# A change to a kernel

A Trainium2 kernel in raw Bass. Each change is traced through the code before it is run; then its result is given, and at the end why.

## The inputs

From the reference program:

~~~python
kernel_name = 'mk_vit_tower_d2_tok_img1024_r4_8de3d7'
~~~

The reference program's inputs, by name, type and shape:

~~~text
x: float32 [128, 3, 128, 128]
L0_tok_pixel_masks: float32 [4, 1, 168, 168]
L0_tok_conv_w: float32 [256, 3, 14, 14]
L0_tok_class_emb: float32 [256]
L0_tok_la_ln_q_g: float32 [256]
L0_tok_la_ln_q_b: float32 [256]
L0_tok_la_wq: float32 [256, 256]
L0_tok_la_ln_kv_g: float32 [256]
L0_tok_la_ln_kv_b: float32 [256]
L0_tok_la_wkv: float32 [256, 512]
L0_tok_la_proj_w: float32 [256, 256]
L0_tok_la_proj_b: float32 [256]
L0_tok_ga_ln_q_g: float32 [256]
L0_tok_ga_ln_q_b: float32 [256]
L0_tok_ga_wq: float32 [256, 256]
L0_tok_ga_ln_kv_g: float32 [256]
L0_tok_ga_ln_kv_b: float32 [256]
L0_tok_ga_wkv: float32 [256, 512]
L0_tok_ga_proj_w: float32 [256, 256]
L0_tok_ga_proj_b: float32 [256]
L0_tok_mod_w: float32 [256, 256]
L0_tok_mod_b: float32 [256]
L0_attn_Wq: float32 [256, 256]
L0_attn_bq: float32 [256]
L0_attn_Wk: float32 [256, 256]
L0_attn_bk: float32 [256]
L0_attn_Wv: float32 [256, 256]
L0_attn_bv: float32 [256]
L0_attn_Wo: float32 [256, 256]
L0_ffn_router_w: float32 [256, 8]
L0_ffn_w1: float32 [8, 256, 1024]
L0_ffn_b1: float32 [8, 1024]
L0_ffn_w2: float32 [8, 1024, 256]
L0_ffn_b2: float32 [8, 256]
L0_ffn_gamma: float32 [8, 256]
L0_ffn_beta: float32 [8, 256]
L1_attn_Wqkv: float32 [768, 256]
L1_attn_Wout: float32 [256, 256]
L1_ffn_base_W: float32 [256, 256]
L1_ffn_base_b: float32 [256]
L1_ffn_shared_A: float32 [16, 256]
L1_ffn_shared_B: float32 [256, 16]
L1_ffn_routed_A: float32 [6, 16, 256]
L1_ffn_routed_B: float32 [6, 256, 16]
L1_ffn_router_W: float32 [6, 256]
L1_ffn_router_b: float32 [6]
~~~

## The kernel

This version passes the check below. Parts that the changes do not touch are left out, as marked.

~~~python
from contextlib import ExitStack
import concourse.bass as bass
from concourse import mybir
ALU = mybir.AluOpType
ACT = mybir.ActivationFunctionType
AX = mybir.AxisListType.X
F32 = mybir.dt.float32
F32R = mybir.dt.float32r
U32 = mybir.dt.uint32
P = 128
C = 256
CH = C // P
NW = 9
# ... lines 14 to 18 left out
H16, D16 = 16, 16
T = NW + 1
QKV = 3 * C
E, FF = 8, 1024
# ... lines 23 to 36 left out
def vision_tower(nc, d, out):
    ctx = ExitStack()
    with ctx:
# ... lines 40 to 42 left out
        def sem(name):
            if name not in sems:
                sems[name] = ctx.enter_context(nc.semaphore(name))
            return sems[name]
        pair = [ctx.enter_context(nc.psum_tensor(f"banks{2 * i}", [P, 2, 512], F32)) for i in range(4)]
        def bank(i, a=0, b=C):
            return pair[i // 2][:, i % 2, a:b]
        h = sb("h", [P, T * C])
        ident = sb("ident", [P, P])
# ... lines 52 to 108 left out
        s_slot = [w_raw[:, 2 * C + i * T * C:2 * C + (i + 1) * T * C] for i in range(3)]
# ... lines 110 to 117 left out
        a_s = sb("a_s", [P, T * T * H16], F32, att)
# ... lines 119 to 121 left out
        a_p = sb("a_p", [P, T * T * H16], F32, att)
        a_max = sb("a_max", [P, T * H16], F32, att)
        a_den = sb("a_den", [P, T * H16], F32, att)
        a_rden = sb("a_rden", [P, T * H16], F32, att)
# ... lines 126 to 203 left out
        def turn(pe, dst, src):
            for c in range(CH):
                last = pe.transpose(dst[:, c * P:(c + 1) * P], src[:, c * P:(c + 1) * P], ident[:, :])
# ... lines 207 to 219 left out
        def batch_of(which, part):
            n = [i for i, b in enumerate(BATCHES) if b[0] == which][part]
# ... lines 222 to 239 left out
        def end_stats(dve, which, part=0):
            add_eps(dve, which, part)
            shift_of(dve, *batch_of(which, part))
        def normalized_scales(act, which, part=0):
# ... lines 244 to 258 left out
        def split_x_hi(act, n, k):
# ... lines 260 to 262 left out
            act.activation(x_hi[:, k, :], xraw[:, k].rearrange("p c b -> p (c b)"), ACT.Copy)\
# ... lines 264 to 268 left out
        def conv(pe, n, k):
            if n > 0 or k >= 2:
                pe.wait_ge(sem("pe_copied"), NP * n + k + 1 - earlier(k, NP))
            if k < 2 and n >= 4:
                pe.wait_ge(sem("localT_made" if k == 0 else "patch_made"), n - 3)
# ... lines 274 to 278 left out
        def copy_pe(act, n, k):
# ... lines 280 to 283 left out
            act.activation(pe_sb[:, k * C:(k + 1) * C], bank(k % 2), ACT.Copy).then_inc(sem("pe_copied"), 1)
# ... lines 285 to 318 left out
        def split_xT_hi(act, n, k):
# ... lines 320 to 322 left out
            act.activation(xg_hi[:, k % 2, :], bank(2 + k % 2), ACT.Copy).then_inc(sem("xg_hi_made"), 1)
# ... lines 324 to 336 left out
        def copy_kv(act, n, k):
# ... lines 338 to 340 left out
            act.activation(kv_of(n)[:, k, :], bank(4 + k % 2, 0, 512), ACT.Copy).then_inc(sem("kv_copied"), 1)
# ... lines 342 to 357 left out
        def copy_q(act, n):
# ... lines 359 to 361 left out
            act.activation(q_sb[:, :], bank(7), ACT.Copy, scale=C ** -0.5).then_inc(sem("q_made"), 1)
# ... lines 363 to 412 left out
        def aggregate(dve, n, half):
            ns = slots_of(n)
            at = slice(half * P, (half + 1) * P)
# ... lines 416 to 419 left out
            dve.tensor_reduce(agg[:, at], vprod[:, 0:ns * C].rearrange("p (k c) -> p c k", k=ns)[:, at], AX, ALU.add)\
# ... lines 421 to 424 left out
        def turn_agg(pe, n):
# ... lines 426 to 428 left out
            else:
                pe.wait_ge(sem("aggT_copied"), n)
            turn(pe, bank(6), agg).then_inc(sem("aggT_done"), 1)
        def copy_aggT(act, n):
# ... lines 433 to 435 left out
            act.activation(aggT[:, :], bank(6), ACT.Copy).then_inc(sem("aggT_copied"), 1)
        def project_agg(pe, n):
            pe.wait_ge(sem("aggT_copied"), n + 1)
# ... lines 439 to 448 left out
        def turn_local(pe, n, b=0):
# ... lines 450 to 452 left out
            else:
                pe.wait_ge(sem("aggT_copied"), n + 1)
# ... lines 455 to 463 left out
        def token_out(dve, n, b=1):
            dve.wait_ge(sem("mod_done"), n + 1)
            dve.tensor_tensor(h_at(n), bank(b), rows[:, C:2 * C], ALU.add).then_inc(sem("patch_made"), 1)
            dve.wait_ge(sem("patch_made"), n + 1)
# ... lines 468 to 567 left out
                if not first and k == 3:
                    weigh(dve, n - 1)
            split_xT_lo(dve, n, 0)
            measure(dve, n + 1, NP - 1)
            for k in range(1, NP):
                split_xT_lo(dve, n, k)
                if not first and k in (2, 3):
                    aggregate(dve, n - 1, k - 2)
                if k == 4:
                    reduce_window(dve, n + 1)
                if n >= 2 and k == 5:
                    copy_localT(dve, n - 2)
                if k == 7:
                    shift_of(dve, n + 1)
                if not first and k == 7:
                    add_local(dve, n - 1)
                if not first and k == 8:
                    local_stats(dve, n - 1)
            if n >= 2:
                token_out(dve, n - 2)
        def local_stats(dve, n):
            dve.wait_ge(sem("local_made"), n + 1)
            tile_stats(dve, "class", n + 1, local[:, n * C:(n + 1) * C])
        def turn_g(pe, s):
            pe.wait_ge(sem("ga_xn_made"), s + 1)
            if s >= 2:
                pe.wait_ge(sem("gnT_made"), CH * (s - 1))
            if s == NW:
                pe.wait_ge(sem("localT_made"), NW)
            dst = bank(6) if s == NW else bank(2 + s % 2)
            turn(pe, dst, redn[:, :] if s == 0 else xn[:, (s - 1) * C:s * C]).then_inc(sem("ga_turned"), 1)
        def project_g(pe, s):
            pe.wait_ge(sem("gnT_made"), CH * (s + 1))
            if s == 0:
                pe.wait_ge(sem("kv_copied"), NP * NW)
                mm_rows(pe, bank(4), gnT[:, 0, :], w_gq, 0, C).then_inc(sem("q_done"), 1)
                return
            if s == 2:
                pe.wait_ge(sem("q_made"), NW + 1)
            elif s == NW:
                pe.wait_ge(sem("patch_made"), NW)
            elif s >= 3:
                pe.wait_ge(sem("kv_copied"), NP * NW + s - 2)
            dst = bank(7, 0, 2 * C) if s == NW else bank(4 + s % 2, 0, 2 * C)
            mm_rows(pe, dst, gnT[:, s % 2, :], w_gkv, 0, 2 * C).then_inc(sem("kv_done"), 1)
        def pe_end(pe):
            turn_g(pe, 0)
            for s in range(NW):
                if s + 1 < NW:
                    turn_g(pe, s + 1)
                project_g(pe, s)
                if s == 2:
                    turn_local(pe, NW - 2)
                if s == 4:
                    project_mod(pe, NW - 2)
            pe.wait_ge(sem("patch_made"), NW - 1)
            pe.wait_ge(sem("kv_copied"), NP * NW + NW - 1)
            pe_start_attention(pe, 0)
            def meanwhile(half_tile):
                if half_tile == 0:
                    turn_agg(pe, NW - 1)
                if half_tile == 1:
                    project_agg(pe, NW - 1)
                if half_tile == 2:
                    turn_local(pe, NW - 1, 6)
                if half_tile == 3:
                    turn_g(pe, NW)
                if half_tile == 4:
                    pe.wait_ge(sem("local_made"), NW)
                    project_mod(pe, NW - 1, 7)
                if half_tile == 5:
                    project_g(pe, NW)
                if half_tile == 13:
                    pe.wait_ge(sem("agg_made"), 2 * (NW + 1))
                    turn(pe, bank(6), agg).then_inc(sem("aggT_done"), 1)
                if half_tile == 14:
                    pe.wait_ge(sem("aggT_copied"), NW + 1)
                    pe.wait_ge(sem("kv_copied"), NP * NW + NW)
                    mm_rows(pe, bank(7), aggT, w_gproj, 0, C).then_inc(sem("proj_done"), 1)
            for t in range(NW):
# ... lines 648 to 653 stand in the diff
            act.wait_ge(sem("ga_turned"), s + 1)
            if s == 2:
                act.wait_ge(sem("q_done"), NW + 1)
            elif s >= 3:
                act.wait_ge(sem("kv_done"), NP * NW + s - 2)
            affine(act, gnT[:, s % 2, :], bank(6) if s == NW else bank(2 + s % 2), GAQ if s == 0 else GAKV, "gnT_made")
        def copy_gkv(act, s):
            act.wait_ge(sem("kv_done"), NP * NW + s)
            act.activation(g_kv[:, s - 1, :], bank(7, 0, 2 * C) if s == NW else bank(4 + s % 2, 0, 2 * C), ACT.Copy)\
               .then_inc(sem("kv_copied"), 1)
        def act_end(act):
            normalized_scales(act, "class", 0)
            act.wait_ge(sem("redT_done"), NW)
            normalize(act, redn[:, :], rows[:, 3 * C:4 * C], 0, 1).then_inc(sem("ga_xn_made"), 1)
            norm_g(act, 1)
            for s in range(NW):
                affine_g(act, s)
                if s + 2 == NW - 1:
                    normalized_scales(act, "class", 1)
                if s + 2 < NW:
                    norm_g(act, s + 2)
                if s == 1:
                    act.wait_ge(sem("q_done"), NW + 1)
                    act.activation(g_q[:, :], bank(4), ACT.Copy, scale=C ** -0.5).then_inc(sem("q_made"), 1)
                if s >= 2:
                    copy_gkv(act, s - 1)
                if s == 5:
                    exponent(act, NW - 1)
            copy_gkv(act, NW - 1)
            normalized_scales(act, "attention 0", 0)
            norm_x(act, 0, 0)
            norm_x(act, 0, 1)
            for t in range(NW):
                copy_xT(act, 0, t)
                if t + 2 in (NW - 2, NW - 1):
                    normalized_scales(act, "attention 0", t + 2 - (NW - 3))
                if t + 2 < NW:
                    norm_x(act, 0, t + 2)
                if t == 0:
                    copy_aggT(act, NW - 1)
                if t == 1:
                    act.wait_ge(sem("vprod_made"), NW)
                if t:
                    copy_qkv(act, 0, t - 1)
                if t == 1:
                    normalized_scales(act, "class", 2)
                    norm_g(act, NW)
                if t == 2:
                    affine_g(act, NW)
                if t == 3:
                    copy_gkv(act, NW)
                if t == 5:
                    exponent(act, NW)
                if t == 7:
                    copy_aggT(act, NW)
            copy_qkv(act, 0, NW - 1)
            normalized_scales(act, "attention 0", 3)
# ... lines 711 to 716 stand in the diff
            inverse_std(pool, *batch_of("attention 0", 1))
            value_prod(pool, NW - 1)
            inverse_std(pool, *batch_of("class", 2))
            pool_scores(pool, 0, 0, 2)
            inverse_std(pool, *batch_of("attention 0", 2))
            value_prod(pool, NW)
            pool_scores(pool, 0, 2, 5)
            inverse_std(pool, *batch_of("attention 0", 3))
            pool_scores(pool, 0, 5, T)
        def dve_end(dve, link):
            add_local(dve, NW - 2)
            local_stats(dve, NW - 2)
            shift_of(dve, *batch_of("attention 0", 0))
            add_eps(dve, "class", 1)
            score(dve, NW - 1, (0,))
            shift_of(dve, *batch_of("class", 1))
            copy_localT(dve, NW - 2)
            score(dve, NW - 1, (1, 2))
            token_out(dve, NW - 2)
            add_eps(dve, "attention 0", 1)
            weigh(dve, NW - 1)
            shift_of(dve, *batch_of("attention 0", 1))
            split_bias(dve)
            for half in range(2):
                aggregate(dve, NW - 1, half)
            add_local(dve, NW - 1)
            local_stats(dve, NW - 1)
            add_eps(dve, "class", 2)
            shift_of(dve, *batch_of("class", 2))
            copy_localT(dve, NW - 1, 6)
            dve_scores(dve, link, 0, 0)
            token_out(dve, NW - 1, 7)
            add_eps(dve, "attention 0", 2)
            dve.tensor_tensor(redT[:, :], rows[:, 2 * C:3 * C], rows[:, 3 * C:4 * C], ALU.add).then_inc(sem("cls_bias"), 1)
            dve_scores(dve, link, 0, 1)
            shift_of(dve, *batch_of("attention 0", 2))
            score(dve, NW)
            weigh(dve, NW)
            dve_scores(dve, link, 0, 2)
            for half in range(2):
                aggregate(dve, NW, half)
            dve_scores(dve, link, 0, 3)
            dve.wait_ge(sem("cls_bias"), 1)
            dve.wait_ge(sem("proj_done"), NW + 1)
            dve.tensor_tensor(h_at(NW), bank(7), redT[:, :], ALU.add).then_inc(sem("patch_made"), 1)
            dve.wait_ge(sem("patch_made"), NW + 1)
            tile_stats(dve, "attention 0", NW, h_at(NW))
            add_eps(dve, "attention 0", 3)
            dve_scores(dve, link, 0, 4)
            shift_of(dve, *batch_of("attention 0", 3))
            for t in range(5, T + 1):
                dve_scores(dve, link, 0, t)
        ENDS = {"qkv_made": 2 * T, "s_made": 2, "exp_made": 2, "p_made": 2}
        HALF = T // 2
        VALUES_ON_POOL = (0, 2, 5, 8)
        SUMS_ON_DVE = (1, 3, 6, 9)
        def seen(layer, name, count):
            return count + layer * ENDS.get(name, T)
# ... lines 775 to 786 stand in the diff
            first, second = (C, 0) if kind == "row" else (0, C)
            return eng.tensor_tensor(slot[:, 0:n * C].rearrange("p (s c) -> p s c", s=n), a_qkv[:, 0:n, first:first + C],
                                     a_qkv[:, t, second:second + C].unsqueeze(1).broadcast_to([P, n, C]), ALU.mult)
        def score_place(kind, t, n):
            s4 = a_s[:, :].rearrange("p (t s h) -> p t s h", t=T, s=T)
            return s4[:, t, 0:n, :] if kind == "row" else s4[:, 0:n, t, :]
        def value_products(eng, layer, t, slot):
            n = keys(layer, t)
            return eng.tensor_tensor(slot[:, 0:n * C].rearrange("p (s h d) -> p s h d", s=n, d=D16),
                                     a_qkv[:, 0:n, 2 * C:3 * C].rearrange("p s (h d) -> p s h d", d=D16),
                                     of_query(a_p, t, n).rearrange("p (s h) -> p s h", s=n).unsqueeze(3)
                                     .broadcast_to([P, n, H16, D16]), ALU.mult)
        VALUES_ON_DVE = [t for t in range(T) if t not in VALUES_ON_POOL]
        def value_slot(t):
            if t in VALUES_ON_POOL:
                return a_prod[:, 2 + VALUES_ON_POOL.index(t) % 2, :]
            return a_prod[:, VALUES_ON_DVE.index(t) % 2, :]
        def wait_value_slot(eng, layer, t):
            mine = VALUES_ON_POOL if t in VALUES_ON_POOL else VALUES_ON_DVE
            i = mine.index(t)
# ... lines 807 to 813 stand in the diff
                    if i >= 2:
                        pool.wait_ge(sem("a_pool_prod_used"), before + i - 1)
                    score_products(pool, kind, t, n, s_slot[1 + i % 2]).then_inc(sem("a_pool_prod_made"), 1)
        def pool_attention(pool, layer):
            if layer == 1:
                inverse_std(pool, *batch_of("attention 1", 0))
                pool_scores(pool, layer, 0, T)
            for t in VALUES_ON_POOL:
                if t in (VALUES_ON_POOL[0], VALUES_ON_POOL[2]):
                    pool.wait_ge(sem("a_p_made"), seen(layer, "p_made", 1 + t // HALF))
                wait_value_slot(pool, layer, t)
                value_products(pool, layer, t, value_slot(t)).then_inc(sem("a_pool_values_made"), 1)
# ... lines 826 to 831 stand in the diff
                pe.wait_ge(sem("ones_made"), 5)
                pe.wait_ge(sem("bias_split"), 2)
            turn_x(pe, layer, 0)
        def turn_x(pe, layer, t):
            pe.wait_ge(sem("a_xn_made"), seen(layer, "xn_made", t + 1))
            if t >= 2:
                pe.wait_ge(sem("a_xT_made"), seen(layer, "xT_made", t - 1))
            turn(pe, bank(t % 2), a_xn[:, t % 2, :]).then_inc(sem("a_turned"), 1)
        def project_tile(pe, layer, t, turn_next, meanwhile=lambda half_tile: None):
            if turn_next:
                turn_x(pe, layer, t + 1)
            pe.wait_ge(sem("a_xT_made"), seen(layer, "xT_made", t + 1))
            if t >= 2:
                pe.wait_ge(sem("a_qkv_made"), seen(layer, "qkv_made", 2 * (t - 1)))
            for half, (dst, a, b) in enumerate(((bank(2 + t % 2, 0, 2 * C), 0, 2 * C), (bank(4 + t % 2), 2 * C, 3 * C))):
                if layer == 0:
                    pe.matmul(dst, pick[:, :], bias_r[:, a:b], start=True, stop=False)
                for c in range(CH):
                    last = pe.matmul(dst, a_xT[:, t % 2, c * P:(c + 1) * P], a_w[layer][:, c, a:b],
                                     start=(layer == 1 and c == 0), stop=(c == CH - 1))
                if half == 1:
                    last.then_inc(sem("a_qkv_done"), 1)
                meanwhile(2 * t + half)
        def pe_attention(pe, layer):
            wo = a_wo[layer]
            def turn_o(t):
                if t >= 2:
                    pe.wait_ge(sem("a_oT_made"), seen(layer, "oT_made", t - 1))
                if t in SUMS_ON_DVE:
                    pe.wait_ge(sem("a_o_made"), len(SUMS_ON_DVE) * layer + SUMS_ON_DVE.index(t) + 1)
                    turn(pe, bank(t % 2), a_o[:, t * C:(t + 1) * C]).then_inc(sem("a_o_turned"), 1)
                    return
                if t in VALUES_ON_POOL:
                    pe.wait_ge(sem("a_pool_values_made"), len(VALUES_ON_POOL) * layer + VALUES_ON_POOL.index(t) + 1)
                else:
                    summed = [q for q in VALUES_ON_DVE if q not in SUMS_ON_DVE]
                    pe.wait_ge(sem("a_dve_values_made"), len(summed) * layer + summed.index(t) + 1)
                ns = keys(layer, t)
                for c in range(CH):
                    for k in range(ns):
                        last = pe.matmul(bank(t % 2, c * P, (c + 1) * P), value_slot(t)[:, k * C + c * P:k * C + (c + 1) * P],
                                         ident[:, :], start=(k == 0), stop=(k == ns - 1))
                last.then_inc(sem("a_o_turned"), 1)
            if layer == 1:
                pe_start_attention(pe, layer)
                for t in range(T):
                    project_tile(pe, layer, t, t + 1 < T)
            def project_o(t):
                pe.wait_ge(sem("a_oT_made"), seen(layer, "oT_made", t + 1))
                if t >= 2:
                    pe.wait_ge(sem("a_h_made"), seen(layer, "h_made", t - 1))
                mm_rows(pe, bank(6 + t % 2), a_oT[:, t % 2, :], wo, 0, C).then_inc(sem("a_o_done"), 1)
            for t in range(T):
                turn_o(t)
                if t:
                    project_o(t - 1)
            project_o(T - 1)
        def norm_x(act, layer, t):
            if t >= 2:
                act.wait_ge(sem("a_turned"), seen(layer, "turned", t - 1))
            normalize(act, a_xn[:, t % 2, :], h_at(t), t, SET[f"attention {layer}"]).then_inc(sem("a_xn_made"), 1)
        def copy_xT(act, layer, t):
            act.wait_ge(sem("a_turned"), seen(layer, "turned", t + 1))
            if t >= 2:
                act.wait_ge(sem("a_qkv_done"), seen(layer, "qkv_done", t - 1))
            act.activation(a_xT[:, t % 2, :], bank(t % 2), ACT.Copy).then_inc(sem("a_xT_made"), 1)
        def copy_qkv(act, layer, t):
            act.wait_ge(sem("a_qkv_done"), seen(layer, "qkv_done", t + 1))
            act.activation(a_qkv[:, t, 0:2 * C], bank(2 + t % 2, 0, 2 * C), ACT.Copy).then_inc(sem("a_qkv_made"), 1)
            act.activation(a_qkv[:, t, 2 * C:3 * C], bank(4 + t % 2), ACT.Copy).then_inc(sem("a_qkv_made"), 1)
        def act_attention(act, layer):
            if layer == 1:
                normalized_scales(act, "attention 1")
                norm_x(act, 1, 0)
                norm_x(act, 1, 1)
                for t in range(T):
                    copy_xT(act, 1, t)
                    if t + 2 < T:
                        norm_x(act, 1, t + 2)
                    if t:
                        copy_qkv(act, 1, t - 1)
                copy_qkv(act, 1, T - 1)
            for g in range(2):
                part = slice(g * HALF * T * H16, (g + 1) * HALF * T * H16)
                act.wait_ge(sem("a_s_made"), seen(layer, "s_made", g + 1))
                act.activation(a_p[:, part], a_s[:, part], ACT.Exp, scale=D16 ** -0.5).then_inc(sem("a_exp_made"), 1)
            for t in range(T):
                act.wait_ge(sem("a_o_turned"), seen(layer, "o_turned", t + 1))
                if t >= 2:
                    act.wait_ge(sem("a_o_done"), seen(layer, "o_done", t - 1))
                act.activation(a_oT[:, t % 2, :], bank(t % 2), ACT.Copy).then_inc(sem("a_oT_made"), 1)
                if layer == 0 and t < PIECES:
                    split_w_hi(act, 0, 0, t)
        def split_bias(dve):
            dve.wait_ge(sem("a_w_loaded"), 80)
            dve.tensor_copy(bias_r[:, :], a_bias[:, :]).then_inc(sem("bias_split"), 1)
            dve.wait_ge(sem("bias_split"), 1)
            dve.tensor_tensor(bias_r[32:64, :], a_bias[32:64, :], bias_r[32:64, :], ALU.subtract)\
               .then_inc(sem("bias_split"), 1)
        def clip(dve, link, layer, kind, t, n):
            if layer == 1:
                st = score_place(kind, t, n)
                link(dve.tensor_scalar(st, st, -40.0, 40.0, ALU.max, ALU.min))
        def add_up(dve, kind, t, n, slot):
            return dve.tensor_reduce(score_place(kind, t, n), slot[:, 0:n * C].rearrange(
                "p (s h d) -> p s h d", s=n, d=D16), AX, ALU.add)
        def dve_scores(dve, link, layer, t):
# ... lines 939 to 954 stand in the diff
                end_stats(dve, "attention 1")
                link(dve.memset(a_s[:, :], NEG4))
                for t in range(T + 1):
                    dve_scores(dve, link, 1, t)
# ... lines 959 to 964 stand in the diff
                return x[:, g * HALF * H16:(g + 1) * HALF * H16].rearrange("p (t h) -> p t h", t=HALF)
            def over_s(x, g):
                return half(x, g).unsqueeze(2).broadcast_to([P, HALF, T, H16])
            for g in range(2):
                s_g = s4[:, g * HALF:(g + 1) * HALF]
                link(dve.tensor_reduce(half(a_max, g), s_g.rearrange("p t s h -> p t h s"), AX, ALU.max))
                dve.tensor_tensor(s_g, s_g, over_s(a_max, g), ALU.subtract).then_inc(sem("a_s_made"), 1)
            for g in range(2):
                p_g = p4[:, g * HALF:(g + 1) * HALF]
                dve.wait_ge(sem("a_exp_made"), seen(layer, "exp_made", g + 1))
                link(dve.tensor_reduce(half(a_den, g), p_g.rearrange("p t s h -> p t h s"), AX, ALU.add))
                link(dve.reciprocal(half(a_rden, g), half(a_den, g)))
                dve.tensor_tensor(p_g, p_g, over_s(a_rden, g), ALU.mult).then_inc(sem("a_p_made"), 1)
            dve.wait_ge(sem("a_p_made"), seen(layer, "p_made", 2))
            added = 0
            for t in VALUES_ON_DVE:
                wait_value_slot(dve, layer, t)
                ins = value_products(dve, layer, t, value_slot(t))
                if t in SUMS_ON_DVE:
                    link(ins)
                    dve.tensor_reduce(a_o[:, t * C:(t + 1) * C],
                                      value_slot(t)[:, 0:keys(layer, t) * C].rearrange("p (s c) -> p c s", c=C), AX, ALU.add)\
                       .then_inc(sem("a_o_made"), 1)
                else:
                    ins.then_inc(sem("a_dve_values_made"), 1)
                while added < t - 3:
                    add_o(dve, layer, added)
                    added += 1
            for t in range(added, T):
                add_o(dve, layer, t)
        def add_o(dve, layer, t):
            dve.wait_ge(sem("a_o_done"), seen(layer, "o_done", t + 1))
            dve.tensor_tensor(h_at(t), bank(6 + t % 2), h_at(t), ALU.add).then_inc(sem("a_h_made"), 1)
            dve.wait_ge(sem("a_h_made"), seen(layer, "h_made", t + 1))
            tile_stats(dve, "experts" if layer == 0 else "low rank", t, h_at(t))
        def top_two(dve, link, x, t8, ti, tf, count):
            for t in range(count):
                dve.max(t8[:, t, :], x[:, t, :])
            link(dve.memset(spare[:, :], 0.0))
            for t in range(count):
                dve.max_index(ti[:, t, :], t8[:, t, :], x[:, t, :])
            link(dve.memset(spare[:, :], 0.0))
            link(dve.tensor_copy(tf[:, :, :], ti[:, :, 0:2]))
        def spread(dve, link, tf, w, hots, dst, n):
            for j in range(2):
                link(dve.tensor_tensor(hots[:, j], iota[:, 0:n].unsqueeze(1).broadcast_to([P, T, n]),
                                       tf[:, :, j:j + 1].broadcast_to([P, T, n]), ALU.is_equal))
                link(dve.tensor_tensor(hots[:, j], hots[:, j], w[:, :, j:j + 1].broadcast_to([P, T, n]), ALU.mult))
            link(dve.tensor_tensor(dst[:, :, :], hots[:, 0], hots[:, 1], ALU.add))
        STEPS = 2 * NB * FC
        LAG = 3
        START = {"gelu_made": 2, "hid_made": 2, "down_made": FC, "res_made": 2, "gm_made": 2}
        def made(name, count):
            return count + START.get(name, 0)
        def where(j):
            par, r = divmod(j, NB * FC)
            b, fc = divmod(r, FC)
            return par, b, fc, par * NB + b
        def pe_experts(pe):
            pe.wait_ge(sem("moe_small_loaded"), 32)
            def turn_x2(t):
                pe.wait_ge(sem("x2_made"), t + 1)
                if t >= 2:
                    pe.wait_ge(sem("x2T_made"), t - 1)
                turn(pe, bank(t % 2), x2[:, t * C:(t + 1) * C]).then_inc(sem("x2_turned"), 1)
            turn_x2(0)
            for t in range(T):
                if t + 1 < T:
                    turn_x2(t + 1)
                pe.wait_ge(sem("x2T_made"), t + 1)
                if t >= 2:
                    pe.wait_ge(sem("lg_made"), t - 1)
                mm_rows(pe, bank(2 + t % 2, 0, E), x2T[:, t, :], w_rt, 0, E).then_inc(sem("lg_done"), 1)
            pe.wait_ge(sem("lg_made"), T)
            pe.wait_ge(sem("xT_split"), 2 * T)
            def turn_gates(b):
                pe.wait_ge(sem("gates_made"), 1)
                if b:
                    pe.wait_ge(sem("gT_made"), b)
                for u in range(BT):
                    last = pe.transpose(bank(6, u * C, u * C + P)[0:E, :], gates[:, BT * b + u, :], ident[:, :])
# ... lines 1046 to 1053 left out
            def up(ep, j):
# ... lines 1055 to 1058 left out
                for c in range(CH):
                    at = c * FF + fc * P
                    last = mm3(pe, bank(fc % 2), (w1_hi[par][:, at:at + P], w1_lo[par][:, at:at + P]),
# ... lines 1062 to 1102 left out
        def split_w_hi(act, ep, par, i):
# ... lines 1104 to 1108 left out
            act.activation(hi, raw, ACT.Copy).then_inc(sem("w_hi_made"), 1)
# ... lines 1110 to 1115 left out
        def act_experts(act):
            act.sem_inc(sem("gelu_made"), START["gelu_made"])
# ... lines 1118 to 1122 left out
            for t in range(T):
# ... lines 1124 to 1126 left out
                act.activation(x2T[:, t, :], bank(t % 2), ACT.Copy).then_inc(sem("x2T_made"), 1)
# ... lines 1128 to 1130 left out
            def copy_gT(b):
                act.wait_ge(sem("g_turned"), b + 1)
                act.activation(gT[:, BT * b:BT * b + BT, :], bank(6, 0, 2 * C)[0:E, :]
                               .rearrange("e (u c) -> e u c", u=BT)[:, :, 0:P], ACT.Copy).then_inc(sem("gT_made"), 1)
# ... lines 1135 to 1150 left out
        def pool_experts(pool):
            inverse_std(pool, *batch_of("experts", 0))
            pool.sem_inc(sem("gm_made"), START["gm_made"])
# ... lines 1154 to 1197 left out
        def dve_experts(dve):
            link = Chain(dve, "moe_link")
            end_stats(dve, "experts")
            for name in ("hid_made", "res_made", "down_made"):
                dve.sem_inc(sem(name), START[name])
            for t in range(T):
                dve.wait_ge(sem("x2T_made"), t + 1)
                src = x2T[:, t, :].rearrange("p (c b) -> p c b", c=CH)
                at = slice(t * P, (t + 1) * P)
                dve.tensor_copy(xT_hi[:, :, at], src).then_inc(sem("xT_split"), 1)
                dve.wait_ge(sem("xT_split"), 2 * t + 1)
                dve.tensor_tensor(xT_lo[:, :, at], src, xT_hi[:, :, at], ALU.subtract).then_inc(sem("xT_split"), 1)
# ... lines 1210 to 1287 left out
        def pe_lora(pe):
# ... lines 1289 to 1307 left out
            for t in range(T + 1):
                if t < T:
# ... lines 1310 to 1312 left out
                    pe.transpose(bank(t % 2, 0, P)[0:LOW, :], z_s[:, t, :], ident[:, :]).then_inc(sem("z_s_turned"), 1)
# ... lines 1314 to 1317 left out
        def act_lora(act):
# ... lines 1319 to 1325 left out
            for t in range(T):
# ... lines 1327 to 1329 left out
                act.activation(z_xT[:, t, :], bank(t % 2), ACT.Copy).then_inc(sem("z_xT_made"), 1)
            act.wait_ge(sem("z_l_made"), 1)
            act.activation(z_p[:, :, :], z_l[:, :, :], ACT.Exp).then_inc(sem("z_exp_made"), 1)
            for t in range(T):
# ... lines 1334 to 1336 left out
                act.activation(z_sT[0:LOW, t % 2, :], bank(t % 2, 0, P)[0:LOW, :], ACT.Copy).then_inc(sem("z_sT_made"), 1)
# ... lines 1338 to 1419 left out
        def _(pool):
            pool.memset(ident[:, :], 0.0).then_inc(sem("ident_zeroed"), 1)
# ... lines 1422 to 1424 left out
            pool.affine_select(out=ident[:, :], in_=ident[:, :], compare_op=ALU.not_equal, fill=1.0,
# ... lines 1426 to 1473 left out
        def _(act):
            act.wait_ge(sem("wc_loaded"), 32)
            act.activation(wc_hi[:, :, :], wc_raw[:, :, :], ACT.Copy).then_inc(sem("wc_made"), 1)
# ... lines 1477 to 1485 left out
            for c in range(CH):
                act.activation(wkv_hi[:, c, :], wkv_raw[:, c, :], ACT.Copy).then_inc(sem("wkv_hi_made"), 1)
# ... lines 1488 to 1502 left out
        def _(dve):
# ... lines 1504 to 1510 left out
            for row in (0, 32):
                dve.memset(pick[row:row + 1, :].bitcast(F32), 1.0).then_inc(sem("ones_made"), 1)
# ... lines 1513 to 1545 left out
def kernel(**inputs):
# ... lines 1547 to 1581 left out
    for name, value in arrays.items():
        feed[f"in_{name}"] = tidy(value)
        d[name] = nc.dram_tensor(f"in_{name}", value.shape, F32, kind="ExternalInput").ap()
    out = nc.dram_tensor("out_h", (P, T, C), F32, kind="ExternalOutput").ap()
    vision_tower(nc, d, out)
    return run_bass_kernel_spmd(nc, [feed], core_ids=[0]).results[0]["out_h"]
~~~

## The check

Each version is built for the chip and then run in the instruction-level simulator with its race detector on. The run must end, and the outputs must be finite and agree with the reference within bounds. A version can fail by a data race, a semaphore race, a deadlock, NaN or inf, wrong values, a read of memory that it has not written, or a refusal by the build. The simulator fills memory that was never written with NaN and refuses most reads of bytes that still belong to an earlier tile.

## Change 1, to the kernel above

~~~diff
--- before.py
+++ after.py
@@ -648,6 +648,8 @@
                 project_tile(pe, 0, t, t + 1 < NW, meanwhile)
             turn_x(pe, 0, NW)
             project_tile(pe, 0, NW, False)
+            for t, kind in SUMS_ON_PE:
+                pe_sum_scores(pe, t, kind)
         def norm_g(act, s):
             normalize(act, xn[:, (s - 1) * C:s * C], local[:, (s - 1) * C:s * C], s, 1).then_inc(sem("ga_xn_made"), 1)
         def affine_g(act, s):
@@ -711,6 +713,7 @@
             norm_x(act, 0, NW)
             copy_xT(act, 0, NW)
             copy_qkv(act, 0, NW)
+            copy_sums(act)
         def pool_end(pool):
             inverse_std(pool, *batch_of("attention 0", 0))
             inverse_std(pool, *batch_of("class", 1))
@@ -775,12 +778,17 @@
         def keys(layer, t):
             return T if layer == 0 else t + 1
         def score_jobs(layer, t):
-            jobs = [("row", t + 1, t % 3 == 2 if layer == 0 else t % 2 == 1)]
+            jobs = [("row", t + 1, t in (2, 5) if layer == 0 else t % 2 == 1)]
             if layer == 0 and t:
                 jobs.append(("column", t, True))
             return jobs
+        SUMS_ON_PE = {(T - 2, "column"): 6, (T - 1, "row"): 7, (T - 1, "column"): 0}
+        def summed_on_pe(layer, t, kind):
+            return layer == 0 and (t, kind) in SUMS_ON_PE
         def pool_jobs(layer):
             return [(t, kind, n) for t in range(T) for kind, n, pooled in score_jobs(layer, t) if pooled]
+        def used_before(layer):
+            return layer * len([0 for t, kind, n in pool_jobs(0) if not summed_on_pe(0, t, kind)])
         def of_query(x, t, n):
             return x[:, t * T * H16:(t * T + n) * H16]
         def score_products(eng, kind, t, n, slot):
@@ -807,7 +815,7 @@
             if i >= 2:
                 eng.wait_ge(sem("a_o_turned"), seen(layer, "o_turned", mine[i - 2] + 1))
         def pool_scores(pool, layer, first, last):
-            before = len(pool_jobs(0)) * layer
+            before = used_before(layer)
             for i, (t, kind, n) in enumerate(pool_jobs(layer)):
                 if first <= t < last:
                     pool.wait_ge(sem("a_qkv_made"), seen(layer, "qkv_made", 2 * t + 1))
@@ -826,6 +834,27 @@
             if layer == 0:
                 for i in range(PIECES):
                     split_w_lo(pool, 0, 0, i)
+        def pe_sum_scores(pe, t, kind):
+            b = SUMS_ON_PE[t, kind]
+            if kind == "row":
+                n, slot = t + 1, s_slot[0]
+                pe.wait_ge(sem("a_last_row_made"), 1)
+                pe.wait_ge(sem("patch_made"), NW + 1)
+            else:
+                i = pool_jobs(0).index((t, kind, t))
+                n, slot = t, s_slot[1 + i % 2]
+                pe.wait_ge(sem("a_pool_prod_made"), i + 1)
+                pe.wait_ge(sem("aggT_copied"), NW + 1)
+            by_channel = slot[:, 0:n * C].rearrange("p (x d) -> p x d", d=D16)
+            for ch in range(D16):
+                last = pe.matmul(bank(b, 0, n * H16), ident[:, :], by_channel[:, :, ch], start=(ch == 0), stop=(ch == D16 - 1))
+            last.then_inc(sem("a_summed"), 1)
+        def copy_sums(act):
+            for i, (t, kind) in enumerate(SUMS_ON_PE):
+                n = t + 1 if kind == "row" else t
+                act.wait_ge(sem("a_summed"), i + 1)
+                act.activation(score_place(kind, t, n), bank(SUMS_ON_PE[t, kind], 0, n * H16)
+                               .rearrange("p (s h) -> p s h", s=n), ACT.Copy).then_inc(sem("a_sums_copied"), 1)
         def pe_start_attention(pe, layer):
             if layer == 0:
                 pe.wait_ge(sem("a_w_loaded"), 80)
@@ -939,16 +968,18 @@
             if t < T:
                 dve.wait_ge(sem("a_qkv_made"), seen(layer, "qkv_made", 2 * t + 1))
                 for kind, n, on_pool in score_jobs(layer, t):
-                    if not on_pool:
+                    if not on_pool and summed_on_pe(layer, t, kind):
+                        score_products(dve, kind, t, n, s_slot[0]).then_inc(sem("a_last_row_made"), 1)
+                    elif not on_pool:
                         link(score_products(dve, kind, t, n, s_slot[0]))
                         link(add_up(dve, kind, t, n, s_slot[0]))
                         clip(dve, link, layer, kind, t, n)
             before = len(pool_jobs(0)) * layer
             for i, (at, kind, n) in enumerate(pool_jobs(layer)):
-                if at == t - 1:
+                if at == t - 1 and not summed_on_pe(layer, at, kind):
                     dve.wait_ge(sem("a_pool_prod_made"), before + i + 1)
                     add_up(dve, kind, at, n, s_slot[1 + i % 2]).then_inc(sem("a_pool_prod_used"), 1)
-                    dve.wait_ge(sem("a_pool_prod_used"), before + i + 1)
+                    dve.wait_ge(sem("a_pool_prod_used"), used_before(layer) + i + 1)
                     clip(dve, link, layer, kind, at, n)
         def dve_attention(dve, layer, link):
             if layer == 1:
@@ -959,6 +990,7 @@
             s4 = a_s[:, :].rearrange("p (t s h) -> p t s h", t=T, s=T)
             p4 = a_p[:, :].rearrange("p (t s h) -> p t s h", t=T, s=T)
             if layer == 0:
+                dve.wait_ge(sem("a_sums_copied"), len(SUMS_ON_PE))
                 link(dve.memset(s4[:, 0, T - 1, :], NEG4))
                 link(dve.memset(s4[:, T - 1, 0, :], NEG4))
             def half(x, g):
~~~

### Trace

1. Hunks in order.
- `pe_end`: three `pe_sum_scores` calls after `project_tile(pe, 0, NW, False)`.
- `act_end`: `copy_sums(act)` after `copy_qkv(act, 0, NW)`.
- Job tables: layer 0 rows on Pool are now t in (2, 5), so row 8 moves to DVE. `SUMS_ON_PE` = (8,column)→bank 6, (9,row)→bank 7, (9,column)→bank 0. `used_before` is new.
- `pool_scores`: `before` becomes `used_before(layer)`.
- New `pe_sum_scores` and `copy_sums`, with semaphores `a_last_row_made`, `a_summed`, `a_sums_copied`.
- `dve_scores`: row 9 only forms products in `s_slot[0]`; summed jobs are skipped; the `a_pool_prod_used` wait is rebased.
- `dve_attention`: wait `a_sums_copied` ≥ 3 before the memsets.

2. Job indices with T = 10. Layer 0 `pool_jobs`: 0 (1,col), 1 (2,row), 2 (2,col), 3 (3,col), 4 (4,col), 5 (5,row), 6 (5,col), 7 (6,col), 8 (7,col), 9 (8,col), 10 (9,col). There are 11 made and 9 used, and the two unused jobs come last, so consecutive numbering of used jobs holds. `used_before(1)` = 9.

3. Pool slots. Job 9 takes `s_slot[2]` and waits used ≥ 8. Jobs 0..7 are then read, including job 7, the last in slot 2. Job 10 takes `s_slot[1]` and waits used ≥ 9, which DVE supplies for job 8 in `dve_scores(8)`. First trip: jobs 0 and 1 do not wait. Middle: job 5 waits ≥ 4, so job 3, the last in slot 2, has been read. Slots agree with the PE formula `s_slot[1 + i % 2]`: i = 9 gives 2, i = 10 gives 1.

4. Layer 1 counts. Rows 1, 3, 5, 7, 9 are five jobs. Pool job i ≥ 2 waits 9 + i − 1. DVE waits made ≥ 11 + i + 1 and used ≥ 9 + i + 1. Layer 0 ended at made 11 and used 9, so each base matches. Can Pool jobs 0 and 1 of layer 1 overwrite slots 1 and 2 while PE still reads layer 0 products? `inverse_std` for "attention 1" comes first, and layer 0's softmax, on which everything later depends, waits for `a_sums_copied` ≥ 3, hence for all PE reads. The body of `inverse_std` is left out, but `a_qkv_made` for layer 1 also stands before the write.

5. PE sum (8,column): waits made ≥ 10, n = 8. `by_channel` is [128, 128, 16]; each `[:, :, ch]` is a [128, 128] fp32 moving operand with step 16 elements. Output `bank(6, 0, 128)`. Row 9: n = 10, 160 columns. Column 9: n = 9, 144 columns. All stay within 512 fp32. The product layout is (s h d), so x = (s h) and summing 16 d values matches `add_up`. The identity is symmetric, and `turn_o` already uses `ident` as second operand with fp32 products. `start` holds at ch 0 only, and no other group is open in these banks, so the `has_written` clear described on the Trainium skill's PSUM page harms nothing. The line declaring `w_raw` is left out; its slots already take fp32 products from DVE and Pool.

6. Bank 6: who used it last? `turn(pe, bank(6), agg)` at half tile 13, read by `copy_aggT(act, NW)`, which raises `aggT_copied` to 10. PE waits `aggT_copied` ≥ NW + 1 = 10. The earlier `affine_g(NW)` read of bank 6 precedes it on Act, and `copy_localT(dve, NW - 1, 6)` is covered by the `localT_made` wait in `turn_g(NW)`.

7. Bank 7: `project_g(NW)` output is read by `copy_gkv(act, NW)`, waited for at half tile 14. The `w_gproj` result is read by DVE for `h_at(NW)`, incrementing `patch_made` to 10: nine `token_out` plus this one. PE waits `patch_made` ≥ 10.

8. Bank 0 has no such wait on its own for the x tiles. Does copy_xT(8) still read it? `project_tile(8)` waits `a_xT_made` ≥ 9 on PE before; tile 9 goes to bank 1. Then the other side: `turn_o(0)` writes bank 0 in attention. It waits `a_pool_values_made`, which follows `a_p_made`, the exponent, `a_s_made`, and DVE's wait `a_sums_copied` ≥ 3. The Act read of bank 0 is the third copy, so it is finished. `project_o(0)` on bank 6 and `project_o(1)` on bank 7 follow later on the same chain.

9. Slot 0. Row 8 on DVE is linked through product and sum, then row 9's product goes in with `a_last_row_made`. PE waits ≥ 1. No later layer 0 job writes slot 0. Layer 1's first row comes after step 4's chain. Any DMA of expert weights into `w_raw` stands in left-out lines, so its guard cannot be read; if it hangs on `a_s_made`, the PE reads are included.

10. `a_s` writers. Act writes s4[0:8, 8], s4[9, 0:10], s4[0:9, 9]. DVE may still be adding (7,column), s4[0:7, 7], or row 8, s4[8, 0:9], because job 9 needs only used ≥ 8. Is that an overlap? Column 7 covers elements 160t + 112..127, column 8 covers 160t + 128..143; row 8 covers 1280..1423. Column 9 ends each row at 160t + 144..159, and row 9 begins at 1440. All are disjoint bytes. Element coverage is complete: row 8's key 9 comes from column 9.

11. The memsets of s4[0, 9] and s4[9, 0] overwrite places that Act has written. The wait `a_sums_copied` ≥ 3 precedes both, so −inf-like values win and are not overwritten. The same wait orders every Act write before the max. `copy_sums` order (8,col), (9,row), (9,col) matches PE's dictionary order, so `a_summed` 1, 2, 3 name the right banks. Shapes [128, n, 16] agree on both sides, with fp32 PSUM reads on ScalarE.

12. Deadlock? PE reaches the sums after tile 9's projection, which lets Act do `copy_qkv(9)` (`a_qkv_made` 19, 20). DVE then makes row 9, Pool makes column 9 after used 9; neither waits on the sums. PE sums, Act copies, DVE resumes. `dve_scores(9)` and `(10)` skip their pooled sums. No cycle.

13. `a_pool_prod_used` could be awaited in left-out lines with an old count; none is visible. The new semaphores each have one incrementing engine and are used only in layer 0.

14. Weighing: the riskiest access is the Act write into `a_s` beside DVE's sums, closed by disjoint bytes and `dve.wait_ge(sem("a_sums_copied"), len(SUMS_ON_PE))`. Reuse of banks 6 and 7 is closed by the `aggT_copied` and `patch_made` waits. No printed line fails, so a pass is forecast.

Verdict before the run: it passes the check (chance of passing: 83 in 100).

### Result

The version passed the check.

## Why change 1 passed

A near version failed with a semaphore race:

~~~text
SemaphoreRace: PE (I-3809) increments semaphore 132:a_pool_prod_used from 9 to 10 and is not ordered after DVE (I-13134)'s wait for it >= 9, which can be met by DVE (I-13132) (incremented it to 9) and also by this update: on hardware the wait may pass after either.
~~~

From that version to this one:

~~~diff
--- before.py
+++ after.py
@@ -788,4 +788,6 @@
         def pool_jobs(layer):
             return [(t, kind, n) for t in range(T) for kind, n, pooled in score_jobs(layer, t) if pooled]
+        def used_before(layer):
+            return layer * len([0 for t, kind, n in pool_jobs(0) if not summed_on_pe(0, t, kind)])
         def of_query(x, t, n):
             return x[:, t * T * H16:(t * T + n) * H16]
@@ -814,5 +816,5 @@
                 eng.wait_ge(sem("a_o_turned"), seen(layer, "o_turned", mine[i - 2] + 1))
         def pool_scores(pool, layer, first, last):
-            before = len(pool_jobs(0)) * layer
+            before = used_before(layer)
             for i, (t, kind, n) in enumerate(pool_jobs(layer)):
                 if first <= t < last:
@@ -848,6 +850,4 @@
                 last = pe.matmul(bank(b, 0, n * H16), ident[:, :], by_channel[:, :, ch], start=(ch == 0), stop=(ch == D16 - 1))
             last.then_inc(sem("a_summed"), 1)
-            if kind == "column":
-                pe.sem_inc(sem("a_pool_prod_used"), 1)
         def copy_sums(act):
             for i, (t, kind) in enumerate(SUMS_ON_PE):
@@ -980,5 +980,5 @@
                     dve.wait_ge(sem("a_pool_prod_made"), before + i + 1)
                     add_up(dve, kind, at, n, s_slot[1 + i % 2]).then_inc(sem("a_pool_prod_used"), 1)
-                    dve.wait_ge(sem("a_pool_prod_used"), before + i + 1)
+                    dve.wait_ge(sem("a_pool_prod_used"), used_before(layer) + i + 1)
                     clip(dve, link, layer, kind, at, n)
         def dve_attention(dve, layer, link):
~~~

The pass rests on `a_pool_prod_used` having one incrementing engine. Layer 0 has 11 Pool jobs. DVE sums jobs 0 to 8 and raises it to 9; PE sums jobs 9 and 10, which are last. Pool job 10 reuses job 8's slot, `s_slot[1]`, and waits for `before + i - 1` = 9, which only DVE's sum of job 8 can supply. Layer 1 starts from 9, as `used_before(1)` says, while the made count starts from 11.

The near version kept 11 as the base and made the count up with `pe.sem_inc(sem("a_pool_prod_used"), 1)` per column. PE's first such increment waits for job 9's product, and Pool may form that once the count is 8, before DVE finishes job 8. So DVE's wait for >= 9 after job 8 can be met by DVE's increment or by PE's; the message names both and shows PE's going from 9 to 10. By the code, Pool's wait for >= 9 could also have passed on PE's increment while DVE still read `s_slot[1]` (not run). The rule behind the message: an increment that a wait did not count, but that could also meet it, must be ordered after the wait or after the increments that the wait counted, and PE's was ordered after neither. Removing `sem_inc` and rebasing both layer 1 waits with `used_before` keeps the counts right without PE.

On a chip. No chip run of this version is shown, and a pass in the simulator leaves that open.

The trace in hindsight. The forecast was right. Steps 2 to 4 decided it: 11 made, 9 used, unused jobs last, bases 11 and 9 for layer 1. Step 13 checked only the new semaphores for a single incrementing engine; for `a_pool_prod_used` that is visible in `add_up(...)`, and it is the property the near version lacked. Step 9 (later loads over `w_raw`), part of step 4 (the body of `inverse_std`) and step 13 (old counts awaited elsewhere) rested on left-out lines; the pass settles these for the simulator only. Step 11 took the value of `NEG4` by guess.

To carry over. When some jobs of a counted series move to another engine, recount the made and used semaphores separately and check each wait's base. If the new engine increments the old semaphore to fill the count, check whether that increment could meet a wait meant for the first engine's.
